# A change to a kernel

A Trainium2 kernel in Tile for eight cores. Each change is traced through the code before it is run; then its result is given, and at the end why.

## The inputs

From the reference program:

~~~python
kernel_name = 'mk_audio_tower_d1_tok_audfeat512_r4_aff45f'
~~~

The reference program's inputs, by name, type and shape, before any split over the cores:

~~~text
x: bfloat16 [32, 256, 64]
L0_tok_W: bfloat16 [128, 320]
L0_tok_b: bfloat16 [128]
L0_tok_gamma: bfloat16 [128]
L0_tok_beta: bfloat16 [128]
L0_attn_qkv_w: bfloat16 [128, 384]
L0_attn_qkv_b: bfloat16 [384]
L0_attn_rpb: bfloat16 [16, 25]
L0_attn_proj_w: bfloat16 [128, 128]
L0_attn_proj_b: bfloat16 [128]
L0_ffn_Wg: bfloat16 [128, 8]
L0_ffn_bg: bfloat16 [8]
L0_ffn_W1: bfloat16 [8, 128, 512]
L0_ffn_b1: bfloat16 [8, 512]
L0_ffn_W2: bfloat16 [8, 512, 128]
L0_ffn_b2: bfloat16 [8, 128]
~~~

## The kernel

This version passes the check below.

~~~python
from concourse import bass, mybir
from concourse.libnrt import PhysicalAddress, get_dma_mask_from_physical, logical_to_physical_core_id
A = mybir.AluOpType
F = mybir.ActivationFunctionType
X = mybir.AxisListType
BF = mybir.dt.bfloat16
F32 = mybir.dt.float32
GROUPS = [list(range(8))]
SLOT_OF = [0, 1, 3, 2]
ORDER = (0, 2, 1, 3, 4, 6, 5, 7)
def input_shard_spec():
    return {"x": (("core_a", "core_b", "hbm"), None, None)}
def ov(ap, off, dims):
    return bass.AP(ap.tensor, ap.offset + off, [list(ap.ap[0])] + [list(d) for d in dims])
def slot_of(gi):
    return 4 * (gi // 4) + SLOT_OF[gi % 4]
def row(ap):
    return ap.rearrange("(o c) -> o c", o=1)
def kernel(tc, ins, outs):
    nc = tc.nc
    v, s, g, pe = nc.vector, nc.scalar, nc.gpsimd, nc.tensor
    out = outs[0]
    x = ins["x"]
    with tc.sbuf_pool(name="sb", bufs=1) as sb, tc.psum_pool(name="ps", bufs=1) as ps:
        def T(shape, dt=BF, name=None, bufs=1):
            return sb.tile(shape, dt, name=name, tag=name, bufs=bufs)
        def P(name, dt=F32):
            return ps.tile([128, 512] if dt == F32 else [128, 1024], dt, name=name, tag="mm", bufs=4)
        def P2(name):
            return ps.tile([128, 2, 512], F32, name=name, tag="big", bufs=2)
        with tc.manual_schedule():
            xs = T([128, 576], name="xs")
            xall = x[:, :, :].rearrange("b t d -> (b t d)")
            base = bass.AP(xall.tensor, xall.offset, [[512, 127], [1, 576]])
            nc.sync.dma_start(out=xs[0:127, :], in_=base)
            wn = T([128, 320], name="wn")
            nc.scalar.dma_start(out=wn[:], in_=ins["L0_tok_W"][:, :])
            nc.scalar.dma_start(out=xs[127:128, 0:512], in_=row(xall[127 * 512 : 128 * 512]))
            nc.gpsimd.dma_start(out=xs[127:128, 512:576], in_=row(xall[0:64]))
            s.preload_act_table_set("natural_log_exp_and_others")
            prow = T([8, 128], name="prow")
            nc.sync.dma_start(out=prow[0:1, :], in_=row(ins["L0_tok_b"][:]))
            nc.sync.dma_start(out=prow[1:2, :], in_=row(ins["L0_tok_gamma"][:]))
            nc.sync.dma_start(out=prow[2:3, :], in_=row(ins["L0_tok_beta"][:]))
            nc.sync.dma_start(out=prow[3:6, :], in_=ins["L0_attn_qkv_b"][:].rearrange("(a c) -> a c", a=3))
            nc.sync.dma_start(out=prow[6:7, :], in_=row(ins["L0_attn_proj_b"][:]))
            qkvw = T([128, 384], name="qkvw")
            nc.sync.dma_start(out=qkvw[:], in_=ins["L0_attn_qkv_w"][:, :])
            pw = T([128, 128], name="pw")
            nc.sync.dma_start(out=pw[:], in_=ins["L0_attn_proj_w"][:, :])
            wg = T([128, 8], name="wg")
            nc.sync.dma_start(out=wg[:], in_=ins["L0_ffn_Wg"][:, :])
            bg = T([128, 8], name="bg")
            nc.sync.dma_start(out=bg[:], in_=row(ins["L0_ffn_bg"][:]).to_broadcast([128, 8]))
            b1n = T([8, 512], name="b1n")
            nc.sync.dma_start(out=b1n[:], in_=ins["L0_ffn_b1"][:, :])
            b2 = T([1, 8, 128], name="b2")
            nc.sync.dma_start(out=b2[:], in_=ins["L0_ffn_b2"][:, :].rearrange("(o e) h -> o e h", o=1))
            idf = T([128, 128], F32, name="idf")
            g.memset(idf[:], 0.0)
            g.affine_select(out=idf[:], in_=idf[:], pattern=[[-1, 128]], compare_op=A.not_equal, fill=1.0, base=0, channel_multiplier=1)
            rp = T([128, 25], name="rp")
            rsrc = ins["L0_attn_rpb"][:, :]
            g.dma_start(out=rp[:], in_=bass.AP(rsrc.tensor, rsrc.offset, [[0, 8], [25, 16], [1, 25]]))
            eps = T([128, 1], F32, name="eps")
            v.memset(eps[:], 1e-5)
            warm = T([128, 512], name="warm")
            v.memset(warm[:], 0.0)
            mo = T([128, 128], name="mo")
            v.memset(mo[:], 1.0 / 128)
            onesr = T([1, 128], name="onesr")
            v.memset(onesr[:], 1.0)
            idb = T([128, 128], name="idb")
            v.tensor_copy(idb[:], idf[:])
            nidb = T([128, 128], name="nidb")
            v.tensor_scalar(nidb[:], idf[:], -1.0, None, A.mult)
            cen = T([128, 128], F32, name="cen")
            v.tensor_scalar(cen[:], idf[:], -1.0 / 128, None, A.add)
            ncen = T([128, 128], F32, name="ncen")
            v.tensor_scalar(ncen[:], cen[:], -1.0, None, A.mult)
            sel = T([16, 2], F32, name="sel")
            v.tensor_reduce(sel[:], ov(idf[0:16, 0:16], 0, [[1, 2], [2, 8]]), X.X, A.add)
            v.tensor_scalar(sel[:], sel[:], 0.125, None, A.mult)
            hs = T([128, 2, 32], name="hs")
            g.memset(hs[:], 1.0)
            for par in range(2):
                g.affine_select(out=hs[:, par, :], in_=hs[:, par, :], pattern=[[-8, 32]], compare_op=A.is_ge, fill=0.0, base=128 * par, channel_multiplier=1)
                g.affine_select(out=hs[:, par, :], in_=hs[:, par, :], pattern=[[8, 32]], compare_op=A.is_ge, fill=0.0, base=7 - 128 * par, channel_multiplier=-1)
            yf = T([128, 2, 512], F32, name="yf")
            yb = T([128, 2, 512], name="yb")
            pv = [T([128, 13, 512], name=f"pv{h}") for h in range(2)]
            gath = [T([126, 8, 256], F32, name=f"gath{h}") for h in range(2)]
            rb = T([128, 14, 63], name="rb")
            g.memset(rb[:, 13, :], -30000.0)
            g.tensor_copy(rb[:, 0:13, :], ov(rp[:], 6, [[1, 13], [0, 63]]))
            for lo in (0, 64):
                for l in range(6):
                    g.tensor_copy(rb[lo : lo + 16, 0:13, l], rp[lo : lo + 16, 12 - l : 25 - l])
            for lo in (32, 96):
                for l in range(57, 63):
                    g.tensor_copy(rb[lo : lo + 16, 0:13, l], rp[lo : lo + 16, 62 - l : 75 - l])
            wp = ps.tile([128, 512], F32, name="wp", tag="big", bufs=2)
            for _ in range(6):
                pe.matmul(wp[:], warm[:, 0:128], warm[:], start=True, stop=True)
            tw = P("tw", BF)
            for k in range(3):
                n = 128 if k < 2 else 64
                pe.transpose(tw[0:n, 128 * k : 128 * k + 128], wn[:, 128 * k : 128 * k + n], idb[:])
            wT = T([128, 3, 128], name="wT")
            cols = T([128, 8], F32, name="cols")
            x2 = [T([128, 512], name=f"x2{h}") for h in range(2)]
            txs = []
            for h in range(2):
                tx8 = P(f"tx8{h}", BF)
                for j in range(8):
                    pe.transpose(tx8[:, 64 * j : 64 * j + 64], xs[64 * h : 64 * h + 64, 64 * j : 64 * j + 128], idb[64 * h : 64 * h + 64, 64 * h : 64 * h + 64])
                txs.append(tx8[:, 0:512].rearrange("p (a c) -> p c a", a=8))
            pt = P("pt", BF)
            pe.transpose(pt[:, 0:7], prow[0:7, :], idb[0:7, 0:7])
            for _ in range(2):
                pe.matmul(wp[:], warm[:, 0:128], warm[:], start=True, stop=True)
            v.tensor_copy(wT[:, 0:2, :], tw[:, 0:256].rearrange("p (a c) -> p a c", a=2))
            v.tensor_copy(wT[0:64, 2, :], tw[0:64, 256:384])
            v.tensor_copy(x2[0][:].rearrange("p (c a) -> p c a", a=8), txs[0])
            s.copy(x2[1][:].rearrange("p (c a) -> p c a", a=8), txs[1])
            v.tensor_copy(cols[:, 0:7], pt[:, 0:7])
            bst = T([128, 4, 6], F32, name="bst")
            for b in range(4):
                cp = P("cp")
                for k in range(3):
                    n = 128 if k < 2 else 64
                    o = 256 * (b % 2) + 2 * k
                    pe.matmul(cp[:, 0:252], wT[0:n, k, :], x2[b // 2][0:n, o : o + 252], start=(k == 0), stop=(k == 2))
                yo = 252 * (b % 2)
                s.activation(yf[:, b // 2, yo : yo + 252], cp[:, 0:252], F.Relu, bias=cols[:, 0:1])
                v.bn_stats(bst[:, b, :], yf[:, b // 2, yo : yo + 252])
            for h in range(2):
                g.tensor_copy(yb[:, h, 0:504], yf[:, h, 0:504])
            Ss = {}
            def bias(hf):
                S = Ss[hf] = P2("S")
                for a in range(2):
                    pe.matmul(S[:, a, 0:441], idb[:], rb[:, 7 * a : 7 * a + 7, :].rearrange("p j l -> p (j l)"), start=True, stop=False, skip_group_check=True)
            bias(0)
            bias(1)
            sm = T([128, 2], F32, name="sm")
            hs4 = T([128, 2, 4, 32], name="hs4")
            g.tensor_copy(hs4[:], ov(hs[:], 0, [[32, 2], [0, 4], [1, 32]]))
            wgf = T([128, 8], F32, name="wgf")
            g.tensor_copy(wgf[:], wg[:])
            dg = T([128, 136], F32, name="dg")
            g.tensor_copy(dg[:, 0:128], idf[:])
            pwg = T([128, 136], name="pwg")
            g.tensor_copy(pwg[:, 0:128], pw[:])
            bqs = T([128, 1], F32, name="bqs")
            sc = 8.0 ** -0.5
            g.tensor_scalar(bqs[:], cols[:, 3:4], sc, None, A.mult)
            v.bn_aggr(sm[:], bst[:])
            v.scalar_tensor_tensor(sm[:, 1:2], sm[:, 0:1], sm[:, 0:1], sm[:, 1:2], A.mult, A.add)
            tps = P("tps")
            pe.transpose(tps[0:2, 0:128], sm[:], idf[:])
            mine = T([2, 128], F32, name="mine")
            v.tensor_copy(mine[:], tps[0:2, 0:128])
            every = T([16, 128], F32, name="every")
            with tc.collective(replica_groups=GROUPS, shared_outs=[every[:]], sems=1) as cc:
                inc = cc.remote_dma_broadcast_einops(every[:], mine[:], remote_sem=cc.sems[0], repeat="R p c -> S (R p) c")
                cc.wait_inc(cc.sems[0], inc, acquire=[every[:]])
            w1 = T([128, 8, 512], name="w1")
            g.dma_start(out=w1[:], in_=ins["L0_ffn_W1"][:, :, :].rearrange("e h i -> h e i"))
            w2 = T([128, 8, 4, 128], name="w2")
            g.dma_start(out=w2[:], in_=ins["L0_ffn_W2"][:, :, :].rearrange("e (i c) h -> i e c h", c=4))
            es = T([128, 2, 128], name="es")
            te = P("te", BF)
            for par in range(2):
                pe.transpose(te[:, 128 * par : 128 * par + 128], hs4[:, par, :, :].rearrange("p r c -> p (r c)"), idb[:])
            pe.transpose(te[:, 256:384], pw[:], idb[:])
            for c in range(4):
                pe.transpose(te[:, 512 + 8 * c : 520 + 8 * c], b1n[:].rearrange("e (i c) -> e c i", c=4)[:, c, :], idb[0:8, 0:8])
            b1 = T([128, 4, 8], F32, name="b1")
            pwTf = T([128, 128], F32, name="pwTf")
            s.copy(pwTf[:], te[:, 256:384])
            s.copy(es[:], te[:, 0:256].rearrange("p (a c) -> p a c", a=2))
            s.copy(b1[:].rearrange("p c e -> p (c e)"), te[:, 512:544])
            gp = P("gp")
            pe.matmul(gp[:, 0:8], cen[:], wgf[:], start=True, stop=True)
            s.copy(dg[:, 128:136], gp[:, 0:8])
            gp2 = P("gp2")
            pe.matmul(gp2[:, 0:8], pwTf[:], dg[:, 128:136], start=True, stop=True)
            s.copy(pwg[:, 128:136], gp2[:, 0:8])
            stp = P("stp")
            pe.matmul(stp[:, 0:2], every[:], sel[:], start=True, stop=True)
            st = T([128, 2], F32, name="st")
            v.tensor_copy(st[:], stp[:, 0:2])
            nv = T([128, 1], F32, name="nv")
            v.scalar_tensor_tensor(nv[:], st[:, 0:1], st[:, 0:1], st[:, 1:2], A.mult, A.subtract)
            s.activation(nv[:], nv[:], F.Ln, scale=-1.0, bias=eps[:])
            s.activation(nv[:], nv[:], F.Exp, scale=-0.5)
            acen = T([128, 128], name="acen")
            v.tensor_scalar(acen[:], cen[:], nv[:], cols[:, 1:2], A.mult, A.mult)
            ca = T([128, 1], F32, name="ca")
            v.tensor_tensor(ca[:], nv[:], cols[:, 1:2], A.mult)
            ncc = T([128, 1], F32, name="ncc")
            v.scalar_tensor_tensor(ncc[:], ca[:], st[:, 0:1], cols[:, 2:3], A.mult, A.subtract)
            ccen = T([128, 1], F32, name="ccen")
            dga = T([128, 136], F32, name="dga")
            cpbb = T([128, 128], F32, name="cpbb")
            cbt = T([128, 136], F32, name="cbt")
            npc = T([128, 1], F32, name="npc")
            g.tensor_tensor(npc[:], cols[:, 6:7], ncc[:], A.subtract)
            g.tensor_copy(cpbb[:], npc[:].to_broadcast([128, 128]))
            g.tensor_scalar(dga[:], dg[:], ca[:], None, A.mult)
            def centre():
                ccp = P("ccp")
                pe.matmul(ccp[:, 0:1], ncen[:], ncc[:], start=True, stop=True)
                v.tensor_copy(ccen[:], ccp[:, 0:1])
            def token_const():
                cbp = P("cbp")
                pe.matmul(cbp[:, 0:136], cpbb[:], dg[:], start=True, stop=True)
                v.tensor_copy(cbt[:], cbp[:, 0:136])
            qkvs, prs, ps_, pns, pxs, h1s, xts, cbs = {}, {}, {}, {}, {}, {}, {}, {}
            xns, hps, rstds, qks, mxs = {}, {}, {}, {}, {}
            for h in range(2):
                qkvs[h] = T([128, 3, 504], name=f"qkv{h}")
                xns[h] = T([128, 504], name=f"xn{h}")
                prs[h] = T([128, 13, 504], name=f"pr{h}")
                pxs[h] = T([128, 13, 504], name=f"px{h}")
            def ln_h(hf, b):
                o = 252 * b
                hp = hps[hf, b] = P("hp")
                pe.matmul(hp[:, 0:252], acen[:], yb[:, hf, o : o + 252], start=True, stop=True)
            def ln_a(hf, b):
                hp = hps[hf, b]
                sq = T([128, 252], name="sq", bufs=2)
                s.activation(sq[:], hp[:, 0:252], F.Square, bias=ccen[:])
                pe.matmul(hp[:, 256:508], mo[:], sq[:], start=True, stop=True, skip_group_check=True)
            def ln_b(hf, b):
                hp = hps[hf, b]
                rstd = rstds[hf, b] = T([128, 252], F32, name="rstd", bufs=2)
                s.activation(rstd[:], hp[:, 256:508], F.Ln, bias=eps[:])
                s.activation(rstd[:], rstd[:], F.Exp, scale=-0.5)
            def ln_c(hf, b):
                o = 252 * b
                xn = xns[hf]
                v.scalar_tensor_tensor(xn[:, o : o + 252], hps[hf, b][:, 0:252], ccen[:], rstds[hf, b][:], A.add, A.mult)
                for i in range(2):
                    qk = qks[hf, b, i] = P("qk")
                    pe.matmul(qk[:, 0:252], qkvw[:, 128 * i : 128 * i + 128], xn[:, o : o + 252], start=True, stop=True)
                s.activation(qkvs[hf][:, 0, o : o + 252], qks[hf, b, 0][:, 0:252], F.Identity, bias=bqs[:], scale=sc)
            def ln_d(hf, b):
                o = 252 * b
                v.tensor_scalar(qkvs[hf][:, 1, o : o + 252], qks[hf, b, 1][:, 0:252], cols[:, 4:5], None, A.add)
            def val(hf):
                vv = P("vv")
                pe.matmul(vv[:, 0:504], qkvw[:, 256:384], xns[hf][:], start=True, stop=True)
                s.activation(qkvs[hf][:, 2, :], vv[:, 0:504], F.Identity, bias=cols[:, 5:6])
            def product(hf, b, a):
                pr, q0, k0, o = prs[hf], qkvs[hf][:, 0, :], qkvs[hf][:, 1, :], 252 * b
                nj, j0 = 7 - a, 7 * a
                g.tensor_tensor(ov(pr[:], 504 * j0 + o, [[504, nj], [246, 2], [1, 6]]), ov(q0, o, [[0, nj], [246, 2], [1, 6]]), ov(k0, o + j0, [[1, nj], [239, 2], [0, 6]]), A.mult)
                v.tensor_tensor(ov(pr[:], 504 * j0 + o + 6, [[504, nj], [1, 240]]), ov(q0, o + 6, [[0, nj], [1, 240]]), ov(k0, o + j0, [[1, nj], [1, 240]]), A.mult)
            def score(hf, b, a):
                S, pr, nj = Ss[hf], prs[hf], 7 - a
                for gi in (0, 2, 1, 3):
                    gi = gi + 4 * b
                    slot = slot_of(gi)
                    pb = 32 * (slot // 2)
                    pe.matmul(S[pb : pb + 32, a, 0 : 63 * nj].rearrange("p (j l) -> p j l", j=nj), hs[:, slot % 2, :], pr[:, 7 * a : 7 * a + nj, 63 * gi : 63 * gi + 63], start=False, stop=False, skip_group_check=True)
            def soft_a(hf):
                S = Ss[hf]
                mx = T([128, 63], name="mx", bufs=2)
                v.tensor_reduce(mx[:], S[:, :, 0:441].rearrange("p a (j l) -> p l a j", j=7), X.XY, A.max)
                mxs[hf] = mx
            def soft_m(hf):
                S, mx = Ss[hf], mxs[hf]
                for a in range(2):
                    pe.matmul(S[:, a, 0:441].rearrange("p (j l) -> p j l", j=7), nidb[:], ov(mx[:], 0, [[0, 7], [1, 63]]), start=False, stop=True, skip_group_check=True)
            def soft_e(hf):
                p_ = ps_[hf] = T([128, 2, 441], name="p_", bufs=2)
                s.activation(p_[:], Ss[hf][:, :, 0:441], F.Exp)
            def soft_s(hf):
                pf = ps_[hf][:].rearrange("p a c -> p (a c)")
                smp = P("smp")
                for j in range(13):
                    pe.matmul(smp[:, 0:63], idb[:], pf[:, 63 * j : 63 * j + 63], start=(j == 0), stop=(j == 12))
                ps_[hf, 1] = smp
            def soft_c(hf):
                pf = ps_[hf][:].rearrange("p a c -> p (a c)")
                rs = T([128, 63], name="rs", bufs=2)
                with nc.allow_low_precision("softmax weights are bf16"):
                    v.reciprocal(rs[:], ps_[hf, 1][:, 0:63])
                pn = pns[hf] = T([128, 13, 63], name="pn", bufs=2)
                v.tensor_tensor(pn[:], pf[:, 0:819].rearrange("p (j l) -> p j l", j=13), ov(rs[:], 0, [[0, 13], [1, 63]]), A.mult)
            def expand(hf, a, part):
                pn, px, nj = pns[hf], pxs[hf], 7 - a
                for slot in ORDER[4 * part : 4 * part + 4]:
                    gi = [k for k in range(8) if slot_of(k) == slot][0]
                    pb = 32 * (slot // 2)
                    ex = P("ex")
                    pe.matmul(ex[:, 0 : 63 * nj], es[pb : pb + 32, slot % 2, :], pn[pb : pb + 32, 7 * a : 7 * a + nj, :].rearrange("p j l -> p (j l)"), start=True, stop=True, tile_position=(pb, 0))
                    s.copy(px[:, 7 * a : 7 * a + nj, 63 * gi : 63 * gi + 63], ex[:, 0 : 63 * nj].rearrange("p (j l) -> p j l", j=nj))
            def weigh(hf, a, bs=(0, 1)):
                px, v0, nj, j0 = pxs[hf], qkvs[hf][:, 2, :], 7 - a, 7 * a
                for b in bs:
                    o = 252 * b
                    g.tensor_tensor(ov(pv[hf][:], 512 * j0 + o, [[512, nj], [246, 2], [1, 6]]), ov(px[:], 504 * j0 + o, [[504, nj], [246, 2], [1, 6]]), ov(v0, o + j0, [[1, nj], [239, 2], [0, 6]]), A.mult)
                    v.tensor_tensor(ov(pv[hf][:], 512 * j0 + o + 6, [[512, nj], [1, 240]]), ov(px[:], 504 * j0 + o + 6, [[504, nj], [1, 240]]), ov(v0, o + j0, [[1, nj], [1, 240]]), A.mult)
            tks, lns = {}, {}
            def project(hf, a):
                if a == 0:
                    tk4 = tks[hf] = P2("tk")
                    tk = tk4[:].rearrange("p a (b c) -> p (a b) c", b=2)
                    for blk in range(4):
                        pe.matmul(tk[0:126, blk, 0:136], yf[:, hf, blk : blk + 501 : 4], dga[:], start=(blk % 2 == 0), stop=False, skip_group_check=True)
                tk = tks[hf][:].rearrange("p a (b c) -> p (a b) c", b=2)
                for blk in range(4):
                    for j in range(7 * a, 13 if a else 7):
                        pe.matmul(tk[0:126, blk, 0:136], pv[hf][:, j, blk : blk + 501 : 4], pwg[:], start=False, stop=(j == 12), skip_group_check=True)
            def norm2_a(hf):
                tk = tks[hf][:].rearrange("p a (b c) -> p (a b) c", b=2)
                h1 = h1s[hf] = T([126, 4, 136], F32, name=f"h1{hf}")
                st2 = T([126, 4, 6], F32, name=f"st2{hf}")
                mv2 = T([126, 4, 2], F32, name=f"mv2{hf}")
                for blk in range(4):
                    v.tensor_tensor(h1[:, blk, :], tk[0:126, blk, 0:136], cbt[0:126, :], A.add)
                for blk in range(4):
                    v.bn_stats(st2[:, blk, :], h1[:, blk, 0:128])
                for blk in range(4):
                    v.bn_aggr(mv2[:, blk, :], st2[:, blk, :])
                rs2 = T([126, 4], F32, name=f"rs2{hf}")
                s.activation(rs2[:], mv2[:, :, 1], F.Ln, bias=eps[0:126, :])
                s.activation(rs2[:], rs2[:], F.Exp, scale=-0.5)
                lns[hf] = (mv2, rs2)
            def norm2_b(hf):
                h1 = h1s[hf]
                mv2, rs2 = lns[hf]
                x2n = T([126, 4, 128], name=f"x2n{hf}")
                for blk in range(4):
                    v.tensor_scalar(x2n[:, blk, :], h1[:, blk, 0:128], mv2[:, blk, 0:1], rs2[:, blk : blk + 1], A.subtract, A.mult)
                tx = P("tx", BF)
                for blk in range(4):
                    pe.transpose(tx[:, 126 * blk : 126 * blk + 126], x2n[:, blk, :], idb[0:126, 0:126])
                xt = xts[hf] = T([128, 504], name=f"xt{hf}")
                v.tensor_copy(xt[:], tx[:, 0:504])
            def route(hf):
                h1 = h1s[hf]
                mv2, rs2 = lns[hf]
                lg = T([126, 4, 8], F32, name=f"lg{hf}")
                v.tensor_tensor(lg[:], h1[:, :, 128:136], ov(rs2[:], 0, [[1, 4], [0, 8]]), A.mult)
                v.tensor_tensor(lg[:], lg[:], ov(bg[0:126, :], 0, [[0, 4], [1, 8]]), A.add)
                m1 = T([126, 4], F32, name=f"m1{hf}")
                v.tensor_reduce(m1[:], lg[:], X.X, A.max)
                v.tensor_tensor(lg[:], lg[:], ov(m1[:], 0, [[1, 4], [0, 8]]), A.subtract)
                ee = T([126, 4, 8], F32, name=f"ee{hf}")
                s.activation(ee[:], lg[:], F.Exp)
                l2 = T([126, 4, 8], F32, name=f"l2{hf}")
                v.tensor_scalar(l2[:], lg[:], 0.0, -1e30, A.is_ge, A.mult)
                v.tensor_tensor(l2[:], l2[:], lg[:], A.add)
                m2 = T([126, 4], F32, name=f"m2{hf}")
                v.tensor_reduce(m2[:], l2[:], X.X, A.max)
                se = T([126, 4], F32, name=f"se{hf}")
                v.tensor_reduce(se[:], ee[:], X.X, A.add)
                v.reciprocal(se[:], se[:])
                cb = cbs[hf] = T([126, 4, 8], F32, name=f"cb{hf}")
                v.tensor_tensor(cb[:], lg[:], ov(m2[:], 0, [[1, 4], [0, 8]]), A.is_ge)
                v.tensor_tensor(cb[:], cb[:], ee[:], A.mult)
                v.tensor_tensor(cb[:], cb[:], ov(se[:], 0, [[1, 4], [0, 8]]), A.mult)
            hts = {}
            def up(hf, e):
                ht = hts[hf, e] = T([128, 4, 504], name="ht", bufs=3)
                for c in range(4):
                    fp = P("fp")
                    lhs = w1[:, e, :].rearrange("p (i c) -> p c i", c=4)[:, c, :]
                    pe.matmul(fp[:, 0:504], lhs, xts[hf][:], start=True, stop=True)
                    s.activation(ht[:, c, :], fp[:, 0:504], F.Gelu_apprx_tanh, bias=b1[:, c, e : e + 1])
            og = [T([126, 4, 128], name=f"og{h}") for h in range(2)]
            def down(hf, e):
                ht, cb = hts[hf, e], cbs[hf]
                y2 = P2("y2")
                yp = y2[0:126, 0, :].rearrange("p (a c) -> p a c", a=4)
                for blk in range(4):
                    pe.matmul(yp[:, blk, :], onesr[:, 0:126], b2[:, e, :], start=(blk == 0), stop=False, skip_group_check=True)
                for c in range(4):
                    for blk in range(4):
                        pe.matmul(yp[:, blk, :], ht[:, c, 126 * blk : 126 * blk + 126], w2[:, e, c, :], start=False, stop=(c == 3), skip_group_check=True)
                for blk in range(4):
                    src = h1s[hf][:, blk, 0:128] if e == 0 else accs[hf][:, blk, :]
                    dst = og[hf][:, blk, :] if e == 7 else accs[hf][:, blk, :]
                    v.scalar_tensor_tensor(dst, yp[:, blk, :], cb[:, blk, e : e + 1], src, A.mult, A.add)
            accs = [T([126, 4, 128], F32, name=f"acc{h}") for h in range(2)]
            def ship(cc, hf):
                for arm in tc.SwitchCoreId([mybir.EngineType.Pool], n=512):
                    rank = arm.logical % 8
                    lg0 = (arm.logical - rank) % 128
                    def phys(lg):
                        return logical_to_physical_core_id(lg, arm.node_id_4, trn_type="TRN2")
                    me, root = phys(lg0 + rank), phys(lg0)
                    assert me == arm.pa.phys
                    pa = PhysicalAddress.from_phys(root)
                    cc.remote_dma(
                        gath[hf][:, rank, :].bitcast(BF),
                        og[hf][:].rearrange("p a c -> p (a c)"),
                        remote_sem=cc.sems[hf],
                        pid=pa.pnc,
                        routing_id=pa.rid,
                        dma_engine_mask=get_dma_mask_from_physical(me, root),
                    )
                    if rank == 0:
                        total = sum(bin(get_dma_mask_from_physical(phys(lg0 + r), root)).count("1") for r in range(8))
                        cc.wait_inc(cc.sems[hf], total, acquire=[gath[hf][:]])
            def store(hf):
                of = out[:, :, :].rearrange("b t c -> (b t c)").rearrange("(r h p f) -> h p r f", r=8, h=2, p=126)
                gv = gath[hf][:].bitcast(BF)
                nc.sync.dma_start(out=of[hf, :, 0:4, :], in_=gv[:, 0:4, :])
                nc.sync.dma_start(out=of[hf, :, 4:8, :], in_=gv[:, 4:8, :])
            ln_h(0, 0)
            ln_h(0, 1)
            centre()
            ln_a(0, 0)
            ln_a(0, 1)
            ln_b(0, 0)
            ln_b(0, 1)
            ln_c(0, 0)
            ln_c(0, 1)
            ln_d(0, 0)
            product(0, 0, 0)
            product(0, 0, 1)
            ln_d(0, 1)
            val(0)
            ln_h(1, 0)
            ln_h(1, 1)
            ln_a(1, 0)
            ln_a(1, 1)
            ln_b(1, 0)
            ln_b(1, 1)
            score(0, 0, 0)
            score(0, 0, 1)
            product(0, 1, 0)
            score(0, 1, 0)
            product(0, 1, 1)
            score(0, 1, 1)
            soft_a(0)
            soft_m(0)
            soft_e(0)
            ln_c(1, 0)
            ln_c(1, 1)
            ln_d(1, 0)
            ln_d(1, 1)
            soft_s(0)
            product(1, 0, 0)
            soft_c(0)
            expand(0, 0, 0)
            val(1)
            product(1, 0, 1)
            product(1, 1, 0)
            expand(0, 0, 1)
            score(1, 0, 0)
            score(1, 0, 1)
            weigh(0, 0, (0,))
            product(1, 1, 1)
            expand(0, 1, 0)
            score(1, 1, 0)
            score(1, 1, 1)
            token_const()
            weigh(0, 0, (1,))
            soft_a(1)
            expand(0, 1, 1)
            soft_m(1)
            soft_e(1)
            project(0, 0)
            weigh(0, 1, (0,))
            soft_s(1)
            weigh(0, 1, (1,))
            soft_c(1)
            expand(1, 0, 0)
            project(0, 1)
            expand(1, 0, 1)
            norm2_a(0)
            weigh(1, 0, (0,))
            norm2_b(0)
            expand(1, 1, 0)
            route(0)
            weigh(1, 0, (1,))
            up(0, 0)
            expand(1, 1, 1)
            weigh(1, 1, (0,))
            project(1, 0)
            up(0, 1)
            weigh(1, 1, (1,))
            project(1, 1)
            norm2_a(1)
            norm2_b(1)
            route(1)
            for h in range(2):
                g.memset(gath[h][:], 0.0)
            seq = [(h, e) for h in range(2) for e in range(8)]
            with tc.collective(replica_groups=GROUPS, shared_outs=[gath[0][:], gath[1][:]], sems=2) as cc:
                for i, (h, e) in enumerate(seq):
                    if 0 < i < 15:
                        up(*seq[i + 1])
                    down(h, e)
                    if e == 7:
                        ship(cc, h)
                        store(h)
~~~

## The check

Each version is built for the chip and then run in the instruction-level simulator with its race detector on. The run must end, and the outputs must be finite and agree with the reference within bounds. A version can fail by a data race, a semaphore race, a deadlock, NaN or inf, wrong values, a read of memory that it has not written, or a refusal by the build. The simulator fills memory that was never written with NaN and refuses most reads of bytes that still belong to an earlier tile. Tile gives a tile its slot at its first write; tiles of one tag take their slots in the order in which the code first writes them, while other ready work may be reordered; a deadlock over slots is found when the kernel is built.

## Change 1, to the kernel above

~~~diff
--- before.py
+++ after.py
@@ -54,8 +54,8 @@
             nc.sync.dma_start(out=bg[:], in_=row(ins["L0_ffn_bg"][:]).to_broadcast([128, 8]))
             b1n = T([8, 512], name="b1n")
             nc.sync.dma_start(out=b1n[:], in_=ins["L0_ffn_b1"][:, :])
-            b2 = T([1, 8, 128], name="b2")
-            nc.sync.dma_start(out=b2[:], in_=ins["L0_ffn_b2"][:, :].rearrange("(o e) h -> o e h", o=1))
+            b2 = T([8, 128], name="b2")
+            nc.sync.dma_start(out=b2[:], in_=ins["L0_ffn_b2"][:, :])
             idf = T([128, 128], F32, name="idf")
             g.memset(idf[:], 0.0)
             g.affine_select(out=idf[:], in_=idf[:], pattern=[[-1, 128]], compare_op=A.not_equal, fill=1.0, base=0, channel_multiplier=1)
@@ -68,8 +68,6 @@
             v.memset(warm[:], 0.0)
             mo = T([128, 128], name="mo")
             v.memset(mo[:], 1.0 / 128)
-            onesr = T([1, 128], name="onesr")
-            v.memset(onesr[:], 1.0)
             idb = T([128, 128], name="idb")
             v.tensor_copy(idb[:], idf[:])
             nidb = T([128, 128], name="nidb")
@@ -305,14 +303,15 @@
                     g.tensor_tensor(ov(pv[hf][:], 512 * j0 + o, [[512, nj], [246, 2], [1, 6]]), ov(px[:], 504 * j0 + o, [[504, nj], [246, 2], [1, 6]]), ov(v0, o + j0, [[1, nj], [239, 2], [0, 6]]), A.mult)
                     v.tensor_tensor(ov(pv[hf][:], 512 * j0 + o + 6, [[512, nj], [1, 240]]), ov(px[:], 504 * j0 + o + 6, [[504, nj], [1, 240]]), ov(v0, o + j0, [[1, nj], [1, 240]]), A.mult)
             tks, lns = {}, {}
-            def project(hf, a):
-                if a == 0:
-                    tk4 = tks[hf] = P2("tk")
-                    tk = tk4[:].rearrange("p a (b c) -> p (a b) c", b=2)
-                    for blk in range(4):
-                        pe.matmul(tk[0:126, blk, 0:136], yf[:, hf, blk : blk + 501 : 4], dga[:], start=(blk % 2 == 0), stop=False, skip_group_check=True)
+            accs = [T([126, 4, 128], F32, name=f"acc{h}") for h in range(2)]
+            def residual(hf):
+                tk4 = tks[hf] = P2("tk")
+                tk = tk4[:].rearrange("p a (b c) -> p (a b) c", b=2)
+                for blk in range(4):
+                    pe.matmul(tk[0:126, blk, 0:136], yf[:, hf, blk : blk + 501 : 4], dga[:], start=(blk % 2 == 0), stop=False, skip_group_check=True)
+            def project(hf, a, blks):
                 tk = tks[hf][:].rearrange("p a (b c) -> p (a b) c", b=2)
-                for blk in range(4):
+                for blk in blks:
                     for j in range(7 * a, 13 if a else 7):
                         pe.matmul(tk[0:126, blk, 0:136], pv[hf][:, j, blk : blk + 501 : 4], pwg[:], start=False, stop=(j == 12), skip_group_check=True)
             def norm2_a(hf):
@@ -364,29 +363,39 @@
                 v.tensor_tensor(cb[:], lg[:], ov(m2[:], 0, [[1, 4], [0, 8]]), A.is_ge)
                 v.tensor_tensor(cb[:], cb[:], ee[:], A.mult)
                 v.tensor_tensor(cb[:], cb[:], ov(se[:], 0, [[1, 4], [0, 8]]), A.mult)
+            def bias2(hf):
+                cb = cbs[hf]
+                ct = P("ct")
+                for blk in range(4):
+                    pe.transpose(ct[0:8, 126 * blk : 126 * blk + 126], cb[:, blk, :], idf[0:126, 0:126])
+                cbT = T([8, 504], name=f"cbT{hf}")
+                v.tensor_copy(cbT[:], ct[0:8, 0:504])
+                yb2 = P("yb2")
+                for blk in range(4):
+                    pe.matmul(yb2[0:126, 128 * blk : 128 * blk + 128], cbT[:, 126 * blk : 126 * blk + 126], b2[:], start=(blk == 0), stop=True, skip_group_check=True)
+                v.tensor_tensor(accs[hf][:], yb2[0:126, :].rearrange("p (a c) -> p a c", a=4), h1s[hf][:, :, 0:128], A.add)
             hts = {}
-            def up(hf, e):
-                ht = hts[hf, e] = T([128, 4, 504], name="ht", bufs=3)
-                for c in range(4):
-                    fp = P("fp")
-                    lhs = w1[:, e, :].rearrange("p (i c) -> p c i", c=4)[:, c, :]
-                    pe.matmul(fp[:, 0:504], lhs, xts[hf][:], start=True, stop=True)
-                    s.activation(ht[:, c, :], fp[:, 0:504], F.Gelu_apprx_tanh, bias=b1[:, c, e : e + 1])
+            ys = {}
+            def up(hf, e, c):
+                if c == 0:
+                    hts[hf, e] = T([128, 4, 504], name="ht", bufs=3)
+                ht = hts[hf, e]
+                fp = P("fp")
+                lhs = w1[:, e, :].rearrange("p (i c) -> p c i", c=4)[:, c, :]
+                pe.matmul(fp[:, 0:504], lhs, xts[hf][:], start=True, stop=True)
+                s.activation(ht[:, c, :], fp[:, 0:504], F.Gelu_apprx_tanh, bias=b1[:, c, e : e + 1])
             og = [T([126, 4, 128], name=f"og{h}") for h in range(2)]
-            def down(hf, e):
-                ht, cb = hts[hf, e], cbs[hf]
-                y2 = P2("y2")
-                yp = y2[0:126, 0, :].rearrange("p (a c) -> p a c", a=4)
-                for blk in range(4):
-                    pe.matmul(yp[:, blk, :], onesr[:, 0:126], b2[:, e, :], start=(blk == 0), stop=False, skip_group_check=True)
-                for c in range(4):
+            def down(hf, e, c):
+                ht, cb, acc = hts[hf, e], cbs[hf], accs[hf]
+                if c == 0:
+                    ys[hf, e] = P2("y2")
+                yp = ys[hf, e][0:126, 0, :].rearrange("p (a c) -> p a c", a=4)
+                for blk in range(4):
+                    pe.matmul(yp[:, blk, :], ht[:, c, 126 * blk : 126 * blk + 126], w2[:, e, c, :], start=(c == 0 and blk == 0), stop=(c == 3), skip_group_check=True)
+                if c == 3:
                     for blk in range(4):
-                        pe.matmul(yp[:, blk, :], ht[:, c, 126 * blk : 126 * blk + 126], w2[:, e, c, :], start=False, stop=(c == 3), skip_group_check=True)
-                for blk in range(4):
-                    src = h1s[hf][:, blk, 0:128] if e == 0 else accs[hf][:, blk, :]
-                    dst = og[hf][:, blk, :] if e == 7 else accs[hf][:, blk, :]
-                    v.scalar_tensor_tensor(dst, yp[:, blk, :], cb[:, blk, e : e + 1], src, A.mult, A.add)
-            accs = [T([126, 4, 128], F32, name=f"acc{h}") for h in range(2)]
+                        dst = og[hf][:, blk, :] if e == 7 else acc[:, blk, :]
+                        v.scalar_tensor_tensor(dst, yp[:, blk, :], cb[:, blk, e : e + 1], acc[:, blk, :], A.mult, A.add)
             def ship(cc, hf):
                 for arm in tc.SwitchCoreId([mybir.EngineType.Pool], n=512):
                     rank = arm.logical % 8
@@ -466,38 +475,50 @@
             expand(0, 1, 1)
             soft_m(1)
             soft_e(1)
-            project(0, 0)
+            residual(0)
             weigh(0, 1, (0,))
             soft_s(1)
+            project(0, 0, (0, 1))
+            soft_c(1)
             weigh(0, 1, (1,))
-            soft_c(1)
             expand(1, 0, 0)
-            project(0, 1)
+            project(0, 0, (2, 3))
+            project(0, 1, (0, 1))
             expand(1, 0, 1)
+            project(0, 1, (2, 3))
+            weigh(1, 0, (0,))
             norm2_a(0)
-            weigh(1, 0, (0,))
+            expand(1, 1, 0)
             norm2_b(0)
-            expand(1, 1, 0)
+            residual(1)
             route(0)
             weigh(1, 0, (1,))
-            up(0, 0)
+            project(1, 0, (0, 1, 2, 3))
             expand(1, 1, 1)
+            for c in range(4):
+                up(0, 0, c)
             weigh(1, 1, (0,))
-            project(1, 0)
-            up(0, 1)
             weigh(1, 1, (1,))
-            project(1, 1)
+            bias2(0)
+            project(1, 1, (0, 1, 2, 3))
             norm2_a(1)
+            for c in range(4):
+                up(0, 1, c)
+                down(0, 0, c)
             norm2_b(1)
             route(1)
             for h in range(2):
                 g.memset(gath[h][:], 0.0)
+            bias2(1)
             seq = [(h, e) for h in range(2) for e in range(8)]
             with tc.collective(replica_groups=GROUPS, shared_outs=[gath[0][:], gath[1][:]], sems=2) as cc:
                 for i, (h, e) in enumerate(seq):
-                    if 0 < i < 15:
-                        up(*seq[i + 1])
-                    down(h, e)
+                    if i == 0:
+                        continue
+                    for c in range(4):
+                        if i < 15:
+                            up(*seq[i + 1], c)
+                        down(h, e, c)
                     if e == 7:
                         ship(cc, h)
                         store(h)
~~~

### Trace

1. Hunks in order.
 - `b2` becomes `T([8, 128])` with experts on partitions, loaded from `ins["L0_ffn_b2"][:, :]`.
 - `onesr` and its memset go.
 - `accs` moves up. `project` splits into `residual(hf)` (tag "big") and `project(hf, a, blks)`.
 - New `bias2(hf)`: two "mm" tiles `ct` and `yb2`, SBUF tile `cbT{hf}`, writes `accs[hf]`.
 - `up` and `down` take a chunk index `c`. `ys` holds the y2 tile; the bias matmuls leave `down`.
 - The call list is reordered; `down(0, 0)` moves before the collective and the loop skips `i == 0`.

2. `b2` and `onesr`. The source was viewed as `(o e) h -> o e h`, so it is [8, 128]; the destination [8, 128] matches it. Uses of `onesr` and the old 3-D `b2` were only in `down`, and that line is gone. The sole reader is now `b2[:]` in `bias2`, after the `nc.sync` load; Tile orders that read. Space: `b2` falls from 2048 to 256 bytes a partition, `onesr` frees 256, and two `cbT` add 2016. The total does not grow.

3. `residual`. It runs the old four matmuls: `start=(blk % 2 == 0)`. `tk` views two banks as four blocks of 256 columns, so blocks 0 and 1 share bank 0, and 2 and 3 share bank 1. Block 0 clears the bank's bits on the four quadrants that 126 partitions touch; block 1 without start finds clear bits and overwrites. The Trainium skill's PSUM page gives this idiom for groups with disjoint columns. Could splitting `project(0, 0, (0, 1))` and `(2, 3)` disturb it? No later start lands in these banks until the tile is released, so every later write adds. Per block, j runs 0..6 then 7..12, each once, for all four blocks of both halves.

4. Does `project` read `pv` columns before they are written? `project(0, 0, (0, 1))` reads j = 0..6, columns up to 501. `weigh(0, 0, (0,))` and `(1,)` are both issued earlier. `project(0, 1, ...)` follows both `weigh(0, 1, ...)` calls. `project(1, 0, (0,1,2,3))` follows `weigh(1, 0, (0,))` and `(1,)`, whose `px` rows come from `expand(1, 0, 0)` and `(1, 0, 1)`, both earlier. `weigh(1, 1, ...)` follows `expand(1, 1, 0)` and `(1, 1, 1)`, and `project(1, 1)` follows that. Each producer precedes its reader.

5. Slots of "big", two of them, in first-write order: wp, S0, S1, tk0, tk1, y2(0,0), y2(0,1), and so on.
 - tk0 takes S0's slot; the last reader `soft_e(0)` is long before `residual(0)`.
 - tk1 takes S1's slot; `soft_e(1)` is before `residual(1)`.
 - y2(0,0) needs tk0 free: its last reader is `norm2_a(0)`, earlier than `down(0, 0, 0)`.
 - y2(0,1) needs tk1 free: `norm2_a(1)` stands before the first `down`.
 - y2 at trip i needs trip i-2's four vector reads, which are issued at c == 3 of that trip.
 Every wait points backward in the code, so no cycle forms.

6. Slots of "mm", four of them. In `bias2`, `ct` is read by one copy before `yb2` is written, and `yb2` is read by one add. `smp` of `soft_s(1)` is read in `soft_c(1)`, now before the four `ex` tiles of `expand(1, 0, 0)`. Each `fp` is read by its own Gelu at once. No tile has its last reader behind four newer first writes.

7. `bias2` operands. `cb[:, blk, :]` is fp32 [126, 8] with identity `idf[0:126, 0:126]` fp32; the output `ct[0:8, 126*blk : +126]` is fp32, the kind of transpose already used for `tps`. The four outputs fill columns 0..503, and the copy reads exactly 0..503. Nothing accumulates there, so repeated flag clearing is harmless. Next, `cbT[:, 126*blk : +126]` is bf16 [8, 126], `b2` bf16 [8, 128], the output [126, 128]: contraction 8 on both, start partition 0 on both. Block 0 starts, blocks 1..3 hit clear bits in disjoint columns and overwrite. The four blocks fill 512 fp32, one bank. The add has one PSUM input and one SBUF input, which the skill allows for VectorE.

8. Values. Before, each expert contributed cb_e·(ht·w2 + b2_e). Now `accs` is seeded with h1 + Σ cb_e·b2_e, and each `down` adds cb_e·(ht·w2). The sums agree; only cb is rounded to bf16 in the bias term, a relative error of about 0.4 % of a bias product. Is `accs[hf]` written first? `bias2(0)` follows `route(0)` and precedes `down(0, 0)`; `bias2(1)` follows `route(1)` and precedes the loop, so `down(1, 0)` is covered. At e == 7 the result goes to `og`, with `acc` as source.

9. `down` start flags: only c == 0 and blk == 0 starts. At c = 0 blocks 1..3 overwrite and set bits; at c = 1..3 all add. Does the interleaved `up` touch this bank? Its `fp` tiles are under "mm", so no.

10. Loop and `ht`, three slots. `up(0, 0)` runs before `bias2(0)`; `up(0, 1, c)` and `down(0, 0, c)` run in pairs. Trip i = 1: `up(0, 2, c)` takes slot 3, `down(0, 1, c)`. Trip 2: `up(0, 3, 0)` needs ht(0,0), released by `down(0, 0, 3)`. Trip 7: `up(1, 0, c)` with `xts[1]` from `norm2_b(1)`, then `ship(cc, 0)`. Trip 14 issues `up(1, 7)`; trip 15 only `down(1, 7, c)`, then `ship(cc, 1)`. Each of the 16 pairs runs once, and `hts` and `ys` are created at c == 0.

11. Collective: `og`, the memsets of `gath`, the semaphores and the totals are unchanged. The part of `down` that moved outside touches no shared tile. The vector write of `og` still precedes the send in the code, and Tile tracks that read.

12. Weighing: no step leaves a fault. The riskiest new access is the read of `acc` at e == 0, closed by `v.tensor_tensor(accs[hf][:], ...)` in `bias2`, called ahead of both halves' first `down`; next come the non-start writes in `yb2`, closed by `start=(blk == 0)`. The forecast is a clean run with values inside bounds.

Verdict before the run: it passes the check (chance of passing: 93 in 100).

### Result

The version passed the check.

## Why change 1 passed

A near version read memory that it had not written, or went out of bounds:

~~~text
concourse.bass_interp.WorkerFailure: Worker process crashed during simulation: 1 (exit code 1), 2 (exit code 1), 3 (exit code 1), 4 (exit code 1), 5 (exit code 1), 6 (exit code 1), 7 (exit code 1), 8 (exit code 1)
Worker 1 raised RuntimeError: Attempt to read data for sbuf tensor pv1_160 (id: 29) accessed memory that's partially uninitialized
(The other workers' errors are in this exception's `raised`, and on stderr.)
~~~

From that version to this one:

~~~diff
--- before.py
+++ after.py
@@ -492,7 +492,7 @@
             norm2_b(0)
             residual(1)
-            project(1, 0, (0, 1, 2, 3))
             route(0)
             weigh(1, 0, (1,))
+            project(1, 0, (0, 1, 2, 3))
             expand(1, 1, 1)
             for c in range(4):
~~~

The easiest place to break was where `project(1, 0, (0, 1, 2, 3))` sits. For each block it reads `pv[hf][:, j, blk : blk + 501 : 4]` with j 0 to 6: 126 columns from `blk` to `blk + 500`, spread over both 252-column halves.

`weigh(1, 0, (0,))` fills columns 0 to 251 of those rows: GpSimd writes 0 to 5 and 246 to 251, VectorE 6 to 245. Only `weigh(1, 0, (1,))` fills 252 to 503. This version issues it on the line before the project.

The near version had the project before `route(0)` and `weigh(1, 0, (1,))`. Its matmuls then read 63 written and 63 unwritten columns per block and j. The message fits: "sbuf tensor pv1_160" is "partially uninitialized". It does not name the reader, but only `project` reads `pv`, and the call `project(1, 0, ...)` is the one line that differs between the two versions.

The deciding rule comes from the check: a plain matmul's read of unwritten memory fails. Dependencies follow the order of the code, so a write issued later cannot feed an earlier read. The base kernel was safe because `project(1, 0)` followed both `weigh(1, 0, ...)` calls.

The new bias path also holds: `bias2` writes all of `accs[hf]` before the first `down` of that half.

On a chip. No chip run of this version is shown, and a pass in the simulator leaves that open.

The trace in hindsight. Step 4 decided it: it names both `weigh(1, 0, ...)` calls as issued ahead of `project(1, 0, (0,1,2,3))`; in the near version the second of them came after it, and that crashed. Step 12 ranked the `acc` read as riskiest instead; that access is closed by `bias2`, as stated there. Recounted and right: 1792 + 256 = 2048 bytes a partition freed (`b2` shrinks from 2048 to 256, `onesr` goes) against 2016 added, three `ht` slots, 16 `up`/`down` pairs, two "big" slots. The pass settles the doubt about bf16 `cbT` rounding for the test's inputs, and that the slot orders of steps 5, 6 and 10 build without a deadlock.

To carry over. When a change splits or moves a consumer among partial producers, list the columns that its strided slice reads and check that every call filling them stands earlier in the code.
